# A change to a kernel

A Trainium2 kernel in raw Bass. Each change is traced through the code before it is run; then its result is given, and at the end why.

## The inputs

The reference program's inputs, by name, type and shape:

~~~text
x: float32 [8, 256, 256]
ctx_1024: float32 [8, 256, 256]
g_xattn: float32 [1]
g_ffn: float32 [1]
L0_xattn_igate_w: float32 [8, 768]
L0_xattn_igate_b: float32 [8]
L0_xattn_fgate_w: float32 [8, 768]
L0_xattn_fgate_b: float32 [8]
L0_xattn_ln_scale: float32 [256]
L0_ffn_gamma1: float32 [256]
L0_ffn_Wq: float32 [256, 256]
L0_ffn_bq: float32 [256]
L0_ffn_Wdown: float32 [256, 64]
L0_ffn_bdown: float32 [64]
L0_ffn_Wup: float32 [64, 512]
L0_ffn_bup: float32 [512]
L0_ffn_Wo: float32 [256, 256]
L0_ffn_bo: float32 [256]
L0_ffn_gamma2: float32 [256]
L0_ffn_Wg: float32 [256, 8]
L0_ffn_bg: float32 [8]
L0_ffn_We: float32 [8, 256, 256]
~~~

## The kernel

This version passes the check below. Parts that the changes do not touch are left out, as marked.

~~~python
from contextlib import ExitStack
import concourse.bass as bass
from concourse import mybir
F32 = mybir.dt.float32
F32R = mybir.dt.float32r
BF16 = mybir.dt.bfloat16
F16 = mybir.dt.float16
ALU = mybir.AluOpType
ACT = mybir.ActivationFunctionType
AX = mybir.AxisListType
P = 128
MASK = 1e30
LN_EPS = 1e-5
RMS_EPS = 1e-6
CELL_EPS = 1e-6
SLOTS = ["A_cell", "B_scores", "X0", "B_max", "M0", "A_x1", "B_shift", "M1", "X1", "B_split", "A_rms",
         "B_values", "X2", "A_norm", "M2", "A_turn", "M3", "X3", "A_down", "X4", "A_q", "A_kv", "B_o", "X5",
         "B_turn_o", "M4", "B_wo", "X6", "M5", "X7", "B_rms", "M6", "B_turn_h2", "M7", "B_gate", "M8"]
class Chain:
    def __init__(self, eng, sem, base, per_round):
        self.eng, self.sem, self.base, self.per_round, self.n = eng, sem, base, per_round, 0
    def step(self, ins):
        ins.then_inc(self.sem, 1)
        self.n += 1
        assert self.n <= self.per_round
        self.eng.wait_ge(self.sem, self.base + self.n)
def at(s, step):
    return isinstance(s, int) and s == step
def wait(eng, sem, value):
    if isinstance(value, int) and value <= 0:
        return
    eng.wait_ge(sem, value)
def build(nc, x, ctx_in, g_xattn, g_ffn, igate_w, igate_b, fgate_w, fgate_b, ln_scale,
          gamma1, Wq, bq, Wdown, bdown, Wup, bup, Wo, bo, gamma2, Wg, bg, We, out):
    B, S, D = x.shape
    NH = igate_w.shape[0]
    DH = D // NH
    H = 16
    HD = D // H
    L = Wdown.shape[1]
    E = Wg.shape[1]
    NJ = S // P
    NC = D // P
    T8 = P // HD
    NG = S // T8
    R = NH * B
    VW = DH + 1
    TRI = P + S
    GP = 32 + NH
    EC = 512 // D
    NX = NJ * E // EC
    QSCALE = float(DH) ** -0.5
    HSCALE = float(HD) ** -0.5
    BIAS = {"q": (0, D), "up": (D, 2 * D), "o": (3 * D, D), "g": (4 * D, 32)}
    NB = 4 * D + 32
    assert (NJ, NC, T8, NG, R) == (2, 2, 8, 32, 64) and NX == 8 and L == 64 and NH == 8
    with ExitStack() as es:
        def sb(name, shape, dt=F32):
            return es.enter_context(nc.sbuf_tensor(name, shape, dt))
        def psum(name):
            return es.enter_context(nc.psum_tensor(name, [P, 512], F32))
        def sem(name):
            return es.enter_context(nc.semaphore(name))
        es.enter_context(nc.allow_non_contiguous_dma(reason="small vectors, once"))
        ident = sb("ident", [P, P])
# ... lines 66 to 69 left out
        block_ones = sb("block_ones", [P, P], F16)
        ones3 = sb("ones3", [3, P], BF16)
        minus_half = sb("minus_half", [P, 4])
        we_hi = sb("we_hi", [P, NC, E * D], F32R)
        we_lo = sb("we_lo", [P, NC, E * D], F32R)
# ... lines 75 to 103 left out
        bs = [sb(f"bs{i}", [P, NJ, 6]) for i in range(2)]
        mv = [sb(f"mv{i}", [P, NJ, 2]) for i in range(2)]
        rstd = [sb(f"rstd{i}", [P, NJ]) for i in range(2)]
        qt_all = sb("qt_all", [P, NC, B * S])
        ct_all = sb("ct_all", [P, NC, B * S])
        m_part = sb("m_part", [R, 3, S], BF16)
        a_t = sb("a_t", [P, NJ, R])
        en_t = sb("en_t", [P, NJ, R])
        qt = sb("qt", [P, NC, S])
        ct = sb("ct", [P, NC, S])
        vals = sb("vals", [P, NJ, NH, VW])
        m_rows = sb("m_rows", [3 * NH, S], BF16)
# ... lines 116 to 148 left out
        work = sb("work", [P, 14 * NJ * D])
        def part(k, parts=P):
            return work[0:parts, k * NJ * D:(k + 1) * NJ * D]
        xb, cb, xn = ([part(2 * k + i).rearrange("p (j d) -> p j d", j=NJ) for i in range(2)] for k in range(3))
        gates = work[0:GP, 6 * NJ * D:10 * NJ * D].rearrange("p (b s) -> p b s", b=B)
        ig, fg, row_a, row_b, row_c, row_m, en_row, zeros = (
            work[0:R, 10 * NJ * D + k * S:10 * NJ * D + (k + 1) * S] for k in range(8))
        we_raw = work[:, 0:NC * E * D].rearrange("p (c e n) -> p c e n", c=NC, e=E)
        x1, y, hn, x2, base, h2, acc, hcell, xf = (
            part(k).rearrange("p (j d) -> p j d", j=NJ) for k in range(9))
# ... lines 159 to 162 left out
        kv_all = sb("kv_all", [P, NG * T8 * 4 * H], F16)
        kv_grp = kv_all[:, :].rearrange("p (i t c) -> p i t c", i=NG, t=T8)
        bias_row = kv_all[0:1, 0:6 * NB].bitcast(F32).rearrange("p (k n) -> p k n", k=3)
        bias_part = kv_all[0:1, 6 * NB:9 * NB].bitcast(BF16).rearrange("p (k n) -> p k n", k=3)
        m_dram = nc.dram_tensor("m_dram", [3, R, S], BF16, kind="Internal").ap()
        q_dram = nc.dram_tensor("q_dram", [S, HD * 2 * H], F16, kind="Internal").ap()
        kv_dram = nc.dram_tensor("kv_dram", [S, H * 4 * H], F16, kind="Internal").ap()
        o_dram = nc.dram_tensor("o_dram", [S, D], F32, kind="Internal").ap()
        sum_dram = nc.dram_tensor("sum_dram", [S, H], F32, kind="Internal").ap()
# ... lines 172 to 175 left out
        woload = sem("woload")
        eload = sem("eload")
        bload = sem("bload")
        xin = [sem(f"xin{i}") for i in range(2)]
        cin = [sem(f"cin{i}") for i in range(2)]
        gload = sem("gload")
        mstore = sem("mstore")
        mload = sem("mload")
        vload = sem("vload")
# ... lines 185 to 195 left out
        e_hi_ready, e_lo_ready = sem("e_hi_ready"), sem("e_lo_ready")
        def pair(name):
            return [sem(f"{name}{i}") for i in range(2)]
        p_bs, p_stat, p_var, p_rstd, p_xn = pair("p_bs"), pair("p_stat"), pair("p_var"), pair("p_rstd"), pair("p_xn")
        p_qT, p_cT, p_qe, p_ce, p_g, p_ge = pair("p_qT"), pair("p_cT"), pair("p_qe"), pair("p_ce"), pair("p_g"), pair("p_ge")
        row_dve, row_act, rows_turned, rows_ready = sem("row_dve"), sem("row_act"), sem("rows_turned"), sem("rows_ready")
        m_split = sem("m_split")
        a_ready = sem("a_ready")
        mb_ready, d_ready, s_ready, c_ready = sem("mb_ready"), sem("d_ready"), sem("s_ready"), sem("c_ready")
        pv_done, o_evict = sem("pv_done"), sem("o_evict")
# ... lines 206 to 225 left out
        def steps(eng, run):
            run(0, True, False, False, False)
            run(1, True, True, False, False)
            run(2, True, True, True, False)
            run(3, True, True, True, True)
            with eng.Fori(4, B) as s:
                run(s, True, True, True, True)
            run(B, False, True, True, True)
            run(B + 1, False, False, True, True)
            run(B + 2, False, False, False, True)
        def apart(eng):
            eng.sem_inc(alone[eng.engine], 1)
        def first_steps(eng, run):
            run(0)
            with eng.Fori(1, B // 2) as i:
                run(i)
        def f32(ap):
            return ap.bitcast(F32)
        def tok(dram):
            return dram.rearrange("(j p) d -> p j d", p=P)
        k_hi, k_lo, v_hi, v_lo = (
# ... lines 247 to 251 left out
        NKV = T8 + 1
        W_LOADS = 16 * 13
        A_CHAIN, B_CHAIN, AB_POOL = 7, 7, 3
        bank_x = [bank_x0, bank_x1]
        turned = [(w0, w1, w2), (bank_m, bank_s, bank_o)]
        def kv_part(j, part):
            return kv_nat[:, j, :, :].rearrange("p r (n l) -> p (r n) l", l=2)[:, :, part]
        block = es.enter_context(nc.Block())
        @block.sync
        def _(sp):
            def first_pass(i):
                for p in range(2):
                    one = bass.ds(2 * i + p, 1)
                    wait(sp, p_xn[p], i)
                    sp.dma_start(xb[p][:, :, :], tok(x[one].rearrange("a s d -> (a s) d")))\
                      .then_inc(xin[p], 16)
                    wait(sp, p_cT[p], i)
                    sp.dma_start(cb[p][:, :, :], tok(ctx_in[one].rearrange("a s d -> (a s) d")))\
                      .then_inc(cin[p], 16)
            first_steps(sp, first_pass)
            sp.wait_ge(zeroed_dve, 1)
            for dst, src in (
                    (wq_raw[:, :, :], Wq.rearrange("(c p) n -> p c n", p=P)),
# ... lines 275 to 286 left out
            for p in range(2):
                sp.wait_ge(p_ge[p], B // 2)
            sp.dma_start(ig[:, :], gates[0:NH, :, :]).then_inc(gload, 16)
            sp.dma_start(fg[:, :], gates[32:GP, :, :]).then_inc(gload, 16)
            rows = P // H
            for c in range(NC):
                for r in range(rows):
                    sp.dma_start(wo_raw[r * H:(r + 1) * H, c, :],
                                 Wo.rearrange("(h d) n -> d h n", d=HD)[c * rows + r]).then_inc(woload, 16)
            sp.wait_ge(m_split, 1)
            sp.dma_start(m_dram.rearrange("k r s -> r k s"), m_part[:, :, :]).then_inc(mstore, 16)
            sp.wait_ge(mstore, 16)
            def load_m(b):
                wait(sp, s_ready, NH * b)
                cols = bass.ds(b * S, S)
                sp.dma_start(qt[:, :, :], qt_all[:, :, cols]).then_inc(mload, 16)
                sp.dma_start(ct[:, :, :], ct_all[:, :, cols]).then_inc(mload, 16)
                sp.dma_start(m_rows[:, :],
                             m_dram.rearrange("k (h b) s -> b (k h) s", b=B)[bass.ds(b, 1)]
                             .rearrange("a r s -> (a r) s")).then_inc(mload, 16)
                wait(sp, pv_done, NH * b)
                for j in range(NJ):
                    sp.dma_start(vals[:, j, :, 0:DH],
                                 ctx_in[bass.ds(b, 1), j * P:(j + 1) * P, :]
                                 .rearrange("a p (h e) -> (a p) h e", e=DH)).then_inc(vload, 16)
            def run(s, m, a, b, x_on, more):
                f, g, e = s - 1, s - 2, s - 3
                if m:
                    wait(sp, stat2, s)
                    sp.dma_start(xf[:, :, :], tok(x[bass.ds(s, 1)].rearrange("a s d -> (a s) d")))\
                      .then_inc(xload, 16)
                if b:
                    sp.wait_ge(o_ready, g + 1)
                    apart(sp)
                    wait(sp, o_loaded, 32 * g)
                    sp.dma_start(o_dst, o_grp[:, :].rearrange("p (i c) -> p i c", c=H)).then_inc(o_stored, 16)
                    sp.wait_ge(sum_ready, g + 1)
                    sp.dma_start(sum_dst, sum_grp[:, :].rearrange("p (i c) -> p i c", c=H)).then_inc(o_stored, 16)
                    sp.wait_ge(o_stored, 32 * (g + 1))
                    wait(sp, oT, g)
                    sp.dma_start(o_nat[:, :, :], tok(o_dram)).then_inc(o_loaded, 16)
                    sp.dma_start(sum_nat[:, :, :], tok(sum_dram)).then_inc(o_loaded, 16)
                if a:
                    if at(s, 1):
                        sp.wait_ge(grp_zeroed, 1)
                    sp.wait_ge(q_lo, f + 1)
                    apart(sp)
                    wait(sp, grp_loaded, 16 * NKV * f)
                    sp.dma_start(tok(q_dram), q_nat[:, :, :, :].rearrange("p j r c -> p j (r c)"))\
                      .then_inc(qkv_stored, 16)
                    sp.wait_ge(kv_lo, NJ * (f + 1))
                    sp.dma_start(tok(kv_dram), kv_nat[:, :, :, :].rearrange("p j r c -> p j (r c)"))\
                      .then_inc(qkv_stored, 16)
                    sp.wait_ge(qkv_stored, 32 * (f + 1))
                    wait(sp, values, f)
                    for t in range(T8):
                        sp.dma_start(kv_grp[t * H:(t + 1) * H, :, t, :], kv_src[t]).then_inc(grp_loaded, 16)
                    sp.dma_start(q_grp[:, :, :], q_src).then_inc(grp_loaded, 16)
                if x_on:
                    sp.wait_ge(mix_acc, NX * EC * (e + 1))
                    sp.dma_start(tok(out[bass.ds(e, 1)].rearrange("a s d -> (a s) d")), acc[:, :, :])\
                      .then_inc(stored, 16)
                if more:
                    load_m(s + 1)
            load_m(0)
            sp.wait_ge(bias_ready, 1)
            sp.dma_start(bias3[:, :], bias_part[:, :, :]).then_inc(bload, 16)
            run(0, True, False, False, False, True)
# ... lines 355 to 365 left out
        def _(pool):
            n = 0
            def made(ins):
                nonlocal n
                ins.then_inc(const_chain, 1)
                n += 1
            for buf, v in ((gw_raw, 0.0), (gb_col, 0.0)):
                pool.memset(buf[:, :], v).then_inc(zeroed, 1) if buf is gb_col else made(pool.memset(buf[:, :], v))
            for buf, v in ((ident, 0.0), (neg_ident, 0.0), (ident_bf, 0.0), (mask_bf, 0.0),
                           (block_ones, 1.0), (ones3, 1.0), (minus_half, -0.5), (zeros, 0.0)):
                made(pool.memset(buf[:, :], v))
            made(pool.memset(head_sel[:, :, :], 0.0))
            pool.wait_ge(const_chain, n)
# ... lines 379 to 394 left out
            pool.wait_ge(const_chain, n)
            pool.memset(vals[:, :, :, :], 1.0).then_inc(consts, 1)
            def first_pass(i):
                for p in range(2):
                    pool.wait_ge(p_stat[p], i + 1)
                    wait(pool, p_xn[p], i)
                    apart(pool)
                    pool.tensor_scalar(rstd[p][:, :], mv[p][:, :, 1], LN_EPS, None, ALU.add).then_inc(p_var[p], 1)
                    pool.wait_ge(p_var[p], i + 1)
                    pool.tensor_tensor(rstd[p][:, :], rstd[p][:, :], minus_half[:, 0:NJ], ALU.pow)\
                        .then_inc(p_rstd[p], 1)
            first_steps(pool, first_pass)
            def run(s, m, a, b, x_on):
                f, g = s - 1, s - 2
                ch_a, ch_b = Chain(pool, a_pool, AB_POOL * f, AB_POOL), Chain(pool, b_pool, AB_POOL * g, AB_POOL)
                for slot in SLOTS:
                    if slot == "A_cell":
                        if a:
                            wait(pool, hm_read, f)
                            apart(pool)
                            pool.tensor_copy(en_b[:, :, :], en_t[:, :, bass.ds(f, NH, B)]).then_inc(en_ready, 1)
                        if m:
                            wait(pool, d_ready, NH * s)
                            apart(pool)
                            pool.tensor_copy(a_b[:, :, :], a_t[:, :, bass.ds(s, NH, B)]).then_inc(a_ready, 1)
                        if at(s, 0):
                            pool.wait_ge(bload, 16)
                            pool.memset(kv_all[:, :].bitcast(mybir.dt.uint32), 0).then_inc(grp_zeroed, 1)
                        if a:
                            pool.wait_ge(stat1, f + 1)
                            apart(pool)
                            ch_a.step(pool.tensor_scalar(fpw[:, 0, :], fmv[:, :, 1], LN_EPS, None, ALU.add))
                            pool.tensor_tensor(frs[:, 0, :], fpw[:, 0, :], minus_half[:, 0:NJ], ALU.pow)\
                                .then_inc(rs_a, 1)
                    if slot == "A_rms" and a:
                        pool.wait_ge(rs_a, f + 1)
                        pool.wait_ge(stat2, f + 1)
                        apart(pool)
                        ch_a.step(pool.tensor_scalar(fpw[:, 0, :], fmv[:, :, 1], LN_EPS, None, ALU.add))
                        apart(pool)
                        ch_a.step(pool.tensor_scalar(fpw[:, 1, :], fmv[:, :, 1], 1.0 + RMS_EPS, LN_EPS * RMS_EPS,
                                                     ALU.mult, ALU.add))
                        pool.tensor_tensor(frs[:, :, :], fpw[:, :, :],
                                           minus_half[:, :].rearrange("p (a b) -> p a b", a=2), ALU.pow)\
                            .then_inc(rs_b, 1)
                        pool.wait_ge(rs_b, f + 1)
                    if slot == "B_split" and b:
                        pool.wait_ge(e_hi, g + 1)
                        wait(pool, values, g)
                        pool.tensor_tensor(prob_lo[:, :], prob[:, :], prob_hi[:, :], ALU.subtract)\
                            .then_inc(e_lo, 1)
                    if slot == "B_rms" and b:
                        pool.wait_ge(stat3, g + 1)
                        wait(pool, h2_ready, g)
                        ch_b.step(pool.tensor_tensor(gpw[:, :], gmv[:, :, 0], gmv[:, :, 0], ALU.mult))
                        ch_b.step(pool.tensor_tensor(gpw[:, :], gpw[:, :], gmv[:, :, 1], ALU.add))
                        apart(pool)
                        ch_b.step(pool.tensor_scalar(gpw[:, :], gpw[:, :], RMS_EPS, None, ALU.add))
                        pool.tensor_tensor(grs[:, :], gpw[:, :], minus_half[:, 0:NJ], ALU.pow).then_inc(rs_c, 1)
                    if slot == "B_turn_h2" and a:
                        wait(pool, x2_ready, f)
                        apart(pool)
                        for j in range(NJ):
                            pool.tensor_scalar(y[:, j, :], x1[:, j, :], fmv[:, j, 0:1], frs[:, 0, j:j + 1],
                                               ALU.subtract, ALU.mult).then_inc(y_ready, 1)
            pool.wait_ge(rows_ready, 2)
            pool.wait_ge(e_hi_ready, 1)
            for c in range(NC):
                ins = pool.tensor_tensor(we_lo[:, c, :], we_raw[:, c, :, :].rearrange("p e n -> p (e n)"),
                                         f32(we_hi[:, c, :]), ALU.subtract)
            ins.then_inc(e_lo_ready, 1)
            steps(pool, run)
        @block.scalar
        def _(act):
# ... lines 469 to 473 left out
                             (gf_col[:, :], g_ffn.rearrange("(a n) -> a n", a=1).to_broadcast([P, 1])),
                             (ls_row[:, :], ln_scale.rearrange("(a n) -> a n", a=1).to_broadcast([P, D]))):
                act.dma_start(dst, src).then_inc(gwload, 16)
            act.wait_ge(gwload, 16 * 7)
            act.activation(tx_col[:, :], gx_col[:, :], ACT.Tanh).then_inc(tanh_ready, 1)
            act.activation(tf_col[:, :], gf_col[:, :], ACT.Tanh).then_inc(tanh_ready, 1)
            act.wait_ge(gw_turned, 1)
            act.activation(gw_t[:, :, :].rearrange("p k g -> p (k g)"), bank_x0[:, 0:2 * NC * GP], ACT.Copy)\
               .then_inc(gw_ready, 1)
            def first_pass(i):
                for p in range(2):
                    cols = bass.ds((2 * i + p) * S, S)
                    act.wait_ge(p_qT[p], i + 1)
                    act.activation(qt_all[:, :, cols],
                                   turned[p][0][:, :].rearrange("p (c s) -> p c s", c=NC), ACT.Copy)\
                       .then_inc(p_qe[p], 1)
                    act.wait_ge(p_g[p], i + 1)
                    act.activation(gates[:, bass.ds(2 * i + p, 1), :].rearrange("p a s -> p (a s)"),
                                   turned[p][2][0:GP, 0:S], ACT.Identity, bias=gb_col[:, 0:1])\
                       .then_inc(p_ge[p], 1)
            first_steps(act, first_pass)
            act.wait_ge(gload, 32)
            for c in range(NC):
                act.dma_start(we_raw[:, c, :, :], We.rearrange("e (c p) n -> c p e n", p=P)[c])\
                   .then_inc(eload, 16)
            act.wait_ge(row_dve, 1)
            act.activation(row_b[:, :], row_a[:, :], ACT.Exp, scale=-1.0).then_inc(row_act, 1)
            act.wait_ge(row_act, 1)
            act.activation(row_c[:, :], row_b[:, :], ACT.Ln, bias=1.0).then_inc(row_act, 1)
            act.wait_ge(row_dve, 6)
            act.activation(en_row[:, :], row_a[:, :], ACT.Exp, scale=-1.0).then_inc(row_act, 1)
            act.wait_ge(rows_turned, 1)
            act.activation(a_t[:, :, :].rearrange("p j r -> p (j r)"), w0[:, 0:NJ * R], ACT.Copy)\
               .then_inc(rows_ready, 1)
            act.activation(en_t[:, :, :].rearrange("p j r -> p (j r)"), w0[:, NJ * R:2 * NJ * R], ACT.Copy,
                           bias=CELL_EPS)\
               .then_inc(rows_ready, 1)
            def split_weights():
                act.wait_ge(eload, 16 * NC)
                for c in range(NC):
                    ins = act.activation(we_hi[:, c, :], we_raw[:, c, :, :].rearrange("p e n -> p (e n)"), ACT.Copy)
                ins.then_inc(e_hi_ready, 1)
                act.wait_ge(wload, W_LOADS)
                act.wait_ge(woload, 16 * NC * P // H)
                act.activation(wq_hi[:, :, :].rearrange("p c (d h) -> p c d h", h=H),
                               wq_raw[:, :, :].rearrange("p c (h d) -> p c d h", d=HD), ACT.Copy)
                act.activation(wo_hi[:, :, :], wo_raw[:, :, :], ACT.Copy)
                for k in range(2):
                    act.activation(wd_hi[:, :, k, :], wd_raw[:, :, :], ACT.Copy)
                act.activation(wg_hi[:, :, :], wg_raw[:, :, :], ACT.Copy)
                for k, order in enumerate(("p (h a d) -> p a d h", "p (h a d) -> p a h d")):
                    ins = act.activation(wu_hi[:, :].rearrange("p (r c a) -> p a r c", a=2, c=H)[:, k],
                                         wu_raw[:, :].rearrange(order, a=2, d=HD)[:, k], ACT.Copy)
                ins.then_inc(w_hi_ready, 1)
            def run(s, m, a, b, x_on):
                f, g, e = s - 1, s - 2, s - 3
                for slot in SLOTS:
# ... lines 531 to 548 left out
                    if slot == "A_kv" and a:
                        for j in range(NJ):
                            act.wait_ge(kv_done, NJ * f + j + 1)
                            act.activation(kv_part(j, 0), (w0, w1)[j][:, :], ACT.Copy).then_inc(kv_hi, 1)
                    if slot[0] == "M" and m:
                        h = int(slot[1:])
                        if h in (NH // 2 + 1, NH):
                            k = 0 if h < NH else 1
                            act.wait_ge(pv_done, NH * s + (k + 1) * NH // 2)
                            wait(act, hm_read, s)
                            act.activation(hm[:, :, k * NH // 2:(k + 1) * NH // 2, :],
# ... lines 560 to 568 left out
                                           bias=a_b[:, 0, h:h + 1], scale=-1.0)
                            act.activation(decay[:, h % 2, S:TRI], bank_m[:, S:TRI], ACT.Exp,
                                           bias=a_b[:, 1, h:h + 1], scale=-1.0).then_inc(d_ready, 1)
                    if slot == "B_scores" and b:
                        act.wait_ge(sc_done, g + 1)
                        wait(act, scT, g)
                        act.activation(sc_sb[:, :], w2[:, :], ACT.Copy).then_inc(sc_copied, 1)
                    if slot == "B_shift" and b:
                        act.wait_ge(shifted, g + 1)
# ... lines 578 to 581 left out
                    if slot == "B_values" and b:
                        act.wait_ge(sums, g + 1)
                        wait(act, o_stored, 32 * g)
                        act.activation(sum_grp[:, :], w1[0:T8, :], ACT.Copy).then_inc(sum_ready, 1)
                        act.wait_ge(values, g + 1)
                        act.activation(o_grp[:, :], w0[:, :], ACT.Copy).then_inc(o_ready, 1)
                    if slot == "B_turn_o" and b:
                        act.wait_ge(oT, g + 1)
# ... lines 590 to 598 left out
                    if slot == "B_turn_h2":
# ... lines 600 to 607 left out
                        if a:
# ... lines 609 to 611 left out
                            act.wait_ge(stat2, f + 1)
                            act.activation(x1_old[:, :, :], x1[:, :, :], ACT.Copy).then_inc(x1_kept, 1)
                    if slot == "B_gate" and b:
                        act.wait_ge(lg_ready, g + 1)
                        act.activation(lg[:, :, :], lg[:, :, :], ACT.Exp).then_inc(eg_ready, 1)
            split_weights()
            steps(act, run)
        @block.vector
        def _(dve):
# ... lines 621 to 625 left out
            dve.wait_ge(tanh_ready, 2)
            dve.tensor_scalar(lst_row[:, :], ls_row[:, :], tx_col[:, 0:1], None, ALU.mult).then_inc(scale_ready, 1)
            dve.wait_ge(scale_ready, 1)
            def first_pass(i):
                for p in range(2):
                    dve.wait_ge(xin[p], 16 * (i + 1))
                    for j in range(NJ):
                        ins = dve.bn_stats(bs[p][:, j, :], xb[p][:, j, :])
                    ins.then_inc(p_bs[p], 1)
                    dve.wait_ge(p_bs[p], i + 1)
                    apart(dve)
                    for j in range(NJ):
                        ins = dve.bn_aggr(mv[p][:, j, :], bs[p][:, j, :])
                    ins.then_inc(p_stat[p], 1)
                    dve.wait_ge(p_rstd[p], i + 1)
                    wait(dve, p_qT[p], i)
                    for j in range(NJ):
                        ins = dve.tensor_scalar(xn[p][:, j, :], xb[p][:, j, :], mv[p][:, j, 0:1],
                                                rstd[p][:, j:j + 1], ALU.subtract, ALU.mult)
                    ins.then_inc(p_xn[p], 1)
                    dve.wait_ge(p_cT[p], i + 1)
                    dve.tensor_copy(ct_all[:, :, bass.ds((2 * i + p) * S, S)],
                                    turned[p][1][:, :].rearrange("p (c s) -> p c s", c=NC)).then_inc(p_ce[p], 1)
            first_steps(dve, first_pass)
            rows = Chain(dve, row_dve, 0, 6)
            dve.wait_ge(gload, 32)
            rows.step(dve.scalar_tensor_tensor(out=row_a[:, :], in0=fg[:, :], scalar=-1.0, in1=fg[:, :],
                                               op0=ALU.mult, op1=ALU.max))
            dve.wait_ge(row_act, 2)
            rows.step(dve.scalar_tensor_tensor(out=row_a[:, :], in0=fg[:, :], scalar=0.0, in1=row_c[:, :],
                                               op0=ALU.min, op1=ALU.subtract))
            rows.step(dve.tensor_tensor_scan(row_b[:, :], row_a[:, :], zeros[:, :], 0.0, ALU.add, ALU.add))
            rows.step(dve.tensor_tensor(row_c[:, :], ig[:, :], row_b[:, :], ALU.subtract))
            rows.step(dve.tensor_tensor_scan(row_m[:, :], row_c[:, :], row_c[:, :], -3.0e38, ALU.max, ALU.max))
            rows.step(dve.tensor_tensor(row_a[:, :], row_b[:, :], row_m[:, :], ALU.add))
# ... lines 661 to 664 left out
            parts.step(dve.tensor_tensor(fg[:, :], row_b[:, :], m_part[:, 1, :], ALU.subtract))
            dve.tensor_copy(m_part[:, 2, :], fg[:, :]).then_inc(m_split, 1)
            dve.wait_ge(wload, W_LOADS)
            for k, order in enumerate(("p (h a d) -> p a d h", "p (h a d) -> p a h d")):
# ... lines 669 to 677 left out
            dve.tensor_copy(bias_part[:, 2, :], bias_row[:, 0, :]).then_inc(bias_ready, 1)
            def split_weights():
                dve.wait_ge(w_hi_ready, 1)
                for c in range(NC):
                    dve.tensor_tensor(wq_lo[:, c, :].rearrange("p (d h) -> p d h", h=H),
                                      wq_raw[:, c, :].rearrange("p (h d) -> p d h", d=HD),
                                      f32(wq_hi[:, c, :]).rearrange("p (d h) -> p d h", h=H), ALU.subtract)
                dve.tensor_tensor(wo_lo[:, :, :], wo_raw[:, :, :], f32(wo_hi[:, :, :]), ALU.subtract)
                for k in range(2):
                    dve.tensor_tensor(wd_lo[:, :, k, :], wd_raw[:, :, :], f32(wd_hi[:, :, k, :]), ALU.subtract)
                dve.tensor_tensor(wg_lo[:, :, :], wg_raw[:, :, :], f32(wg_hi[:, :, :]), ALU.subtract)
                for k, order in enumerate(("p (h a d) -> p a d h", "p (h a d) -> p a h d")):
                    ins = dve.tensor_tensor(
                        wu_lo[:, :].rearrange("p (r c a) -> p a r c", a=2, c=H)[:, k],
                        wu_raw[0:L, :].rearrange(order, a=2, d=HD)[:, k],
                        f32(wu_hi[0:L, :]).rearrange("p (r c a) -> p a r c", a=2, c=H)[:, k], ALU.subtract)
                ins.then_inc(w_lo_ready, 1)
            def stats(ch, src, done, index, bn, mean_var):
                for j in range(NJ):
                    ins = dve.bn_stats(bn[:, j, :], src[:, j, :])
                ch.step(ins)
                apart(dve)
                for j in range(NJ):
                    ins = dve.bn_aggr(mean_var[:, j, :], bn[:, j, :])
                ins.then_inc(done, 1)
            def run(s, m, a, b, x_on):
                f, g, e = s - 1, s - 2, s - 3
                ch_a, ch_b = Chain(dve, a_chain, A_CHAIN * f, A_CHAIN), Chain(dve, b_chain, B_CHAIN * g, B_CHAIN)
                for slot in SLOTS:
# ... lines 707 to 821 left out
                    if slot == "B_gate" and b:
# ... lines 823 to 825 left out
                        dve.tensor_tensor(lg[:, :, :], logits, gmax[:, :].unsqueeze(2).to_broadcast([P, NJ, E]),
                                          ALU.subtract).then_inc(lg_ready, 1)
                        dve.wait_ge(eg_ready, g + 1)
                        ch_b.step(dve.tensor_reduce(gmax[:, :], lg[:, :, :], AX.X, ALU.add))
# ... lines 830 to 852 left out
        def _(pe):
            def split_mm(dst, a_hi, a_lo, b_hi, b_lo, start, stop):
                pe.matmul(dst, a_hi, b_hi, start=start, stop=False, skip_group_check=True)
                pe.matmul(dst, a_hi, b_lo, start=False, stop=False, skip_group_check=True)
                return pe.matmul(dst, a_lo, b_hi, start=False, stop=stop, skip_group_check=True)
            def bias_mm(dst, name):
                off, size = BIAS[name]
                return pe.matmul(dst, ones3[:, :], bias3[:, off:off + size], start=False, stop=True,
                                 skip_group_check=True)
# ... lines 862 to 868 left out
            def first_pass(i):
                for p in range(2):
                    pe.wait_ge(cin[p], 16 * (i + 1))
                    wait(pe, p_ce[p], i)
                    for c in range(NC):
                        for j in range(NJ):
                            ins = pe.transpose(turned[p][1][:, c * S + j * P:c * S + (j + 1) * P],
                                               cb[p][:, j, c * P:(c + 1) * P], ident[:, :])
                    ins.then_inc(p_cT[p], 1)
                    pe.wait_ge(p_xn[p], i + 1)
                    wait(pe, p_qe[p], i)
                    for c in range(NC):
                        for j in range(NJ):
                            ins = pe.transpose(turned[p][0][:, c * S + j * P:c * S + (j + 1) * P],
                                               xn[p][:, j, c * P:(c + 1) * P], ident[:, :])
                    ins.then_inc(p_qT[p], 1)
                    pe.wait_ge(p_qe[p], i + 1)
                    pe.wait_ge(p_ce[p], i + 1)
                    wait(pe, p_ge[p], i)
                    cols = bass.ds((2 * i + p) * S, S)
                    for k in range(2 * NC):
                        src = (qt_all if k < NC else ct_all)[:, k % NC, cols]
                        ins = pe.matmul(turned[p][2][0:GP, 0:S], gw_t[:, k, :], src,
                                        start=(k == 0), stop=(k == 2 * NC - 1))
                    ins.then_inc(p_g[p], 1)
# ... lines 894 to 1076 left out
_INS = ["x", "ctx_1024", "g_xattn", "g_ffn", "L0_xattn_igate_w", "L0_xattn_igate_b", "L0_xattn_fgate_w",
# ... lines 1078 to 1080 left out
def kernel(**inputs):
# ... lines 1082 to 1086 left out
    for name in _INS:
        a = np.ascontiguousarray(inputs[name])
        arrays[f"in_{name}"] = a
        args.append(nc.dram_tensor(f"in_{name}", a.shape, mybir.dt.from_np(a.dtype), kind="ExternalInput").ap())
    out = nc.dram_tensor("out", arrays["in_x"].shape, F32, kind="ExternalOutput").ap()
# ... lines 1092 to 1095 left out
~~~

## The check

Each version is built for the chip and then run in the instruction-level simulator with its race detector on. The run must end, and the outputs must be finite and agree with the reference within bounds. A version can fail by a data race, a semaphore race, a deadlock, NaN or inf, wrong values, a read of memory that it has not written, or a refusal by the build. The simulator fills memory that was never written with NaN and refuses most reads of bytes that still belong to an earlier tile.

## Change 1, to the kernel above

~~~diff
--- before.py
+++ after.py
@@ -149,10 +149,10 @@
         work = sb("work", [P, 14 * NJ * D])
         def part(k, parts=P):
             return work[0:parts, k * NJ * D:(k + 1) * NJ * D]
-        xb, cb, xn = ([part(2 * k + i).rearrange("p (j d) -> p j d", j=NJ) for i in range(2)] for k in range(3))
-        gates = work[0:GP, 6 * NJ * D:10 * NJ * D].rearrange("p (b s) -> p b s", b=B)
-        ig, fg, row_a, row_b, row_c, row_m, en_row, zeros = (
-            work[0:R, 10 * NJ * D + k * S:10 * NJ * D + (k + 1) * S] for k in range(8))
+        x_all, c_all = (w[:, :, :].bitcast(F32).rearrange("p c n -> p (c n)")
+                        .rearrange("p (b j d) -> p b j d", b=B, j=NJ) for w in (we_hi, we_lo))
+        xn = [part(8 + i).rearrange("p (j d) -> p j d", j=NJ) for i in range(2)]
+        gates = work[0:GP, 10 * NJ * D:14 * NJ * D].rearrange("p (b s) -> p b s", b=B)
         we_raw = work[:, 0:NC * E * D].rearrange("p (c e n) -> p c e n", c=NC, e=E)
         x1, y, hn, x2, base, h2, acc, hcell, xf = (
             part(k).rearrange("p (j d) -> p j d", j=NJ) for k in range(9))
@@ -163,6 +163,10 @@
         kv_all = sb("kv_all", [P, NG * T8 * 4 * H], F16)
         kv_grp = kv_all[:, :].rearrange("p (i t c) -> p i t c", i=NG, t=T8)
         bias_row = kv_all[0:1, 0:6 * NB].bitcast(F32).rearrange("p (k n) -> p k n", k=3)
+        rows0 = NG * T8 * 4 * H - 8 * 2 * S
+        ig, fg, row_a, row_b, row_c, row_m, en_row, zeros = (
+            kv_all[0:R, rows0 + 2 * k * S:rows0 + 2 * (k + 1) * S].bitcast(F32) for k in range(8))
+        assert 9 * NB <= rows0
         bias_part = kv_all[0:1, 6 * NB:9 * NB].bitcast(BF16).rearrange("p (k n) -> p k n", k=3)
         m_dram = nc.dram_tensor("m_dram", [3, R, S], BF16, kind="Internal").ap()
         q_dram = nc.dram_tensor("q_dram", [S, HD * 2 * H], F16, kind="Internal").ap()
@@ -259,16 +263,22 @@
         block = es.enter_context(nc.Block())
         @block.sync
         def _(sp):
-            def first_pass(i):
-                for p in range(2):
-                    one = bass.ds(2 * i + p, 1)
-                    wait(sp, p_xn[p], i)
-                    sp.dma_start(xb[p][:, :, :], tok(x[one].rearrange("a s d -> (a s) d")))\
-                      .then_inc(xin[p], 16)
-                    wait(sp, p_cT[p], i)
-                    sp.dma_start(cb[p][:, :, :], tok(ctx_in[one].rearrange("a s d -> (a s) d")))\
-                      .then_inc(cin[p], 16)
-            first_steps(sp, first_pass)
+            def load_qk(b):
+                cols = bass.ds(b * S, S)
+                sp.dma_start(qt[:, :, :], qt_all[:, :, cols]).then_inc(mload, 16)
+                sp.dma_start(ct[:, :, :], ct_all[:, :, cols]).then_inc(mload, 16)
+            def load_max(b):
+                sp.dma_start(m_rows[:, :],
+                             m_dram.rearrange("k (h b) s -> b (k h) s", b=B)[bass.ds(b, 1)]
+                             .rearrange("a r s -> (a r) s")).then_inc(mload, 16)
+            def load_v(b):
+                for j in range(NJ):
+                    sp.dma_start(vals[:, j, :, 0:DH],
+                                 ctx_in[bass.ds(b, 1), j * P:(j + 1) * P, :]
+                                 .rearrange("a p (h e) -> (a p) h e", e=DH)).then_inc(vload, 16)
+            for b in range(B):
+                sp.dma_start(x_all[:, b], tok(x[b])).then_inc(xin[b % 2], 16)
+                sp.dma_start(c_all[:, b], tok(ctx_in[b])).then_inc(cin[b % 2], 16)
             sp.wait_ge(zeroed_dve, 1)
             for dst, src in (
                     (wq_raw[:, :, :], Wq.rearrange("(c p) n -> p c n", p=P)),
@@ -288,27 +298,13 @@
                 sp.wait_ge(p_ge[p], B // 2)
             sp.dma_start(ig[:, :], gates[0:NH, :, :]).then_inc(gload, 16)
             sp.dma_start(fg[:, :], gates[32:GP, :, :]).then_inc(gload, 16)
+            load_qk(0)
+            load_v(0)
             rows = P // H
             for c in range(NC):
                 for r in range(rows):
                     sp.dma_start(wo_raw[r * H:(r + 1) * H, c, :],
                                  Wo.rearrange("(h d) n -> d h n", d=HD)[c * rows + r]).then_inc(woload, 16)
-            sp.wait_ge(m_split, 1)
-            sp.dma_start(m_dram.rearrange("k r s -> r k s"), m_part[:, :, :]).then_inc(mstore, 16)
-            sp.wait_ge(mstore, 16)
-            def load_m(b):
-                wait(sp, s_ready, NH * b)
-                cols = bass.ds(b * S, S)
-                sp.dma_start(qt[:, :, :], qt_all[:, :, cols]).then_inc(mload, 16)
-                sp.dma_start(ct[:, :, :], ct_all[:, :, cols]).then_inc(mload, 16)
-                sp.dma_start(m_rows[:, :],
-                             m_dram.rearrange("k (h b) s -> b (k h) s", b=B)[bass.ds(b, 1)]
-                             .rearrange("a r s -> (a r) s")).then_inc(mload, 16)
-                wait(sp, pv_done, NH * b)
-                for j in range(NJ):
-                    sp.dma_start(vals[:, j, :, 0:DH],
-                                 ctx_in[bass.ds(b, 1), j * P:(j + 1) * P, :]
-                                 .rearrange("a p (h e) -> (a p) h e", e=DH)).then_inc(vload, 16)
             def run(s, m, a, b, x_on, more):
                 f, g, e = s - 1, s - 2, s - 3
                 if m:
@@ -347,8 +343,15 @@
                     sp.dma_start(tok(out[bass.ds(e, 1)].rearrange("a s d -> (a s) d")), acc[:, :, :])\
                       .then_inc(stored, 16)
                 if more:
-                    load_m(s + 1)
-            load_m(0)
+                    sp.wait_ge(s_ready, NH * (s + 1))
+                    load_qk(s + 1)
+                    load_max(s + 1)
+                    sp.wait_ge(pv_done, NH * (s + 1))
+                    load_v(s + 1)
+            sp.wait_ge(m_split, 1)
+            sp.dma_start(m_dram.rearrange("k r s -> r k s"), m_part[:, :, :]).then_inc(mstore, 16)
+            sp.wait_ge(mstore, 16)
+            load_max(0)
             sp.wait_ge(bias_ready, 1)
             sp.dma_start(bias3[:, :], bias_part[:, :, :]).then_inc(bload, 16)
             run(0, True, False, False, False, True)
@@ -418,6 +421,12 @@
                             apart(pool)
                             pool.tensor_copy(a_b[:, :, :], a_t[:, :, bass.ds(s, NH, B)]).then_inc(a_ready, 1)
                         if at(s, 0):
+                            pool.wait_ge(e_hi_ready, 1)
+                            for c in range(NC):
+                                ins = pool.tensor_tensor(we_lo[:, c, :],
+                                                         we_raw[:, c, :, :].rearrange("p e n -> p (e n)"),
+                                                         f32(we_hi[:, c, :]), ALU.subtract)
+                            ins.then_inc(e_lo_ready, 1)
                             pool.wait_ge(bload, 16)
                             pool.memset(kv_all[:, :].bitcast(mybir.dt.uint32), 0).then_inc(grp_zeroed, 1)
                         if a:
@@ -458,11 +467,6 @@
                             pool.tensor_scalar(y[:, j, :], x1[:, j, :], fmv[:, j, 0:1], frs[:, 0, j:j + 1],
                                                ALU.subtract, ALU.mult).then_inc(y_ready, 1)
             pool.wait_ge(rows_ready, 2)
-            pool.wait_ge(e_hi_ready, 1)
-            for c in range(NC):
-                ins = pool.tensor_tensor(we_lo[:, c, :], we_raw[:, c, :, :].rearrange("p e n -> p (e n)"),
-                                         f32(we_hi[:, c, :]), ALU.subtract)
-            ins.then_inc(e_lo_ready, 1)
             steps(pool, run)
         @block.scalar
         def _(act):
@@ -474,6 +478,9 @@
                              (gf_col[:, :], g_ffn.rearrange("(a n) -> a n", a=1).to_broadcast([P, 1])),
                              (ls_row[:, :], ln_scale.rearrange("(a n) -> a n", a=1).to_broadcast([P, D]))):
                 act.dma_start(dst, src).then_inc(gwload, 16)
+            for c in range(NC):
+                act.dma_start(we_raw[:, c, :, :], We.rearrange("e (c p) n -> c p e n", p=P)[c])\
+                   .then_inc(eload, 16)
             act.wait_ge(gwload, 16 * 7)
             act.activation(tx_col[:, :], gx_col[:, :], ACT.Tanh).then_inc(tanh_ready, 1)
             act.activation(tf_col[:, :], gf_col[:, :], ACT.Tanh).then_inc(tanh_ready, 1)
@@ -492,10 +499,6 @@
                                    turned[p][2][0:GP, 0:S], ACT.Identity, bias=gb_col[:, 0:1])\
                        .then_inc(p_ge[p], 1)
             first_steps(act, first_pass)
-            act.wait_ge(gload, 32)
-            for c in range(NC):
-                act.dma_start(we_raw[:, c, :, :], We.rearrange("e (c p) n -> c p e n", p=P)[c])\
-                   .then_inc(eload, 16)
             act.wait_ge(row_dve, 1)
             act.activation(row_b[:, :], row_a[:, :], ACT.Exp, scale=-1.0).then_inc(row_act, 1)
             act.wait_ge(row_act, 1)
@@ -508,11 +511,14 @@
             act.activation(en_t[:, :, :].rearrange("p j r -> p (j r)"), w0[:, NJ * R:2 * NJ * R], ACT.Copy,
                            bias=CELL_EPS)\
                .then_inc(rows_ready, 1)
+            act.wait_ge(eload, 16 * NC)
+            for p in range(2):
+                act.wait_ge(p_xn[p], B // 2)
+                act.wait_ge(p_cT[p], B // 2)
+            for c in range(NC):
+                ins = act.activation(we_hi[:, c, :], we_raw[:, c, :, :].rearrange("p e n -> p (e n)"), ACT.Copy)
+            ins.then_inc(e_hi_ready, 1)
             def split_weights():
-                act.wait_ge(eload, 16 * NC)
-                for c in range(NC):
-                    ins = act.activation(we_hi[:, c, :], we_raw[:, c, :, :].rearrange("p e n -> p (e n)"), ACT.Copy)
-                ins.then_inc(e_hi_ready, 1)
                 act.wait_ge(wload, W_LOADS)
                 act.wait_ge(woload, 16 * NC * P // H)
                 act.activation(wq_hi[:, :, :].rearrange("p c (d h) -> p c d h", h=H),
@@ -569,6 +575,8 @@
                                            bias=a_b[:, 0, h:h + 1], scale=-1.0)
                             act.activation(decay[:, h % 2, S:TRI], bank_m[:, S:TRI], ACT.Exp,
                                            bias=a_b[:, 1, h:h + 1], scale=-1.0).then_inc(d_ready, 1)
+                        if h == 2 and at(s, 0):
+                            split_weights()
                     if slot == "B_scores" and b:
                         act.wait_ge(sc_done, g + 1)
                         wait(act, scT, g)
@@ -614,7 +622,6 @@
                     if slot == "B_gate" and b:
                         act.wait_ge(lg_ready, g + 1)
                         act.activation(lg[:, :, :], lg[:, :, :], ACT.Exp).then_inc(eg_ready, 1)
-            split_weights()
             steps(act, run)
         @block.vector
         def _(dve):
@@ -630,17 +637,18 @@
                 for p in range(2):
                     dve.wait_ge(xin[p], 16 * (i + 1))
                     for j in range(NJ):
-                        ins = dve.bn_stats(bs[p][:, j, :], xb[p][:, j, :])
+                        ins = dve.bn_stats(bs[p][:, j, :], x_all[:, 2 * i + p, j, :])
                     ins.then_inc(p_bs[p], 1)
                     dve.wait_ge(p_bs[p], i + 1)
                     apart(dve)
                     for j in range(NJ):
                         ins = dve.bn_aggr(mv[p][:, j, :], bs[p][:, j, :])
                     ins.then_inc(p_stat[p], 1)
+                for p in range(2):
                     dve.wait_ge(p_rstd[p], i + 1)
                     wait(dve, p_qT[p], i)
                     for j in range(NJ):
-                        ins = dve.tensor_scalar(xn[p][:, j, :], xb[p][:, j, :], mv[p][:, j, 0:1],
+                        ins = dve.tensor_scalar(xn[p][:, j, :], x_all[:, 2 * i + p, j, :], mv[p][:, j, 0:1],
                                                 rstd[p][:, j:j + 1], ALU.subtract, ALU.mult)
                     ins.then_inc(p_xn[p], 1)
                     dve.wait_ge(p_cT[p], i + 1)
@@ -873,8 +881,9 @@
                     for c in range(NC):
                         for j in range(NJ):
                             ins = pe.transpose(turned[p][1][:, c * S + j * P:c * S + (j + 1) * P],
-                                               cb[p][:, j, c * P:(c + 1) * P], ident[:, :])
+                                               c_all[:, 2 * i + p, j, c * P:(c + 1) * P], ident[:, :])
                     ins.then_inc(p_cT[p], 1)
+                for p in range(2):
                     pe.wait_ge(p_xn[p], i + 1)
                     wait(pe, p_qe[p], i)
                     for c in range(NC):
@@ -882,6 +891,7 @@
                             ins = pe.transpose(turned[p][0][:, c * S + j * P:c * S + (j + 1) * P],
                                                xn[p][:, j, c * P:(c + 1) * P], ident[:, :])
                     ins.then_inc(p_qT[p], 1)
+                for p in range(2):
                     pe.wait_ge(p_qe[p], i + 1)
                     pe.wait_ge(p_ce[p], i + 1)
                     wait(pe, p_ge[p], i)
~~~

### Trace

1. Hunks in order.
 - Views: `x_all`, `c_all` lie over `we_hi`, `we_lo`; `xn` moves to parts 8 and 9, `gates` to parts 10 to 13 of `work`.
 - The eight row buffers move from `work` to the tail of `kv_all`.
 - SP: the throttled `first_pass` becomes sixteen unthrottled DMAs on `xin[0..1]`, `cin[0..1]`; `load_m` splits into `load_qk`, `load_max`, `load_v`, with the first q/c and value loads issued earlier.
 - Pool: the `we_lo` subtraction moves into slot A_cell at s=0.
 - ACT: `we_raw` loads move to the start, the `we_hi` copy goes ahead of the steps, and the remaining `split_weights()` moves into slot M2 at s=0.
 - DVE and PE: `first_pass` reads `x_all`, `c_all`, and its p loops are divided.

2. Sizes. The asserts give NJ=2, NC=2, R=64, NH=8, so B=8. D=NC*P=256, S=256, EC=2, and NX=8 gives E=8. `we_hi` holds 2*8*256=4096 words per partition; `x_all` needs 8*2*256=4096. They match, with b=7 ending exactly at the end. `xn` covers words 4096 to 5120 of `work`, `gates` 5120 to 7168, and `we_raw` 0 to 4096. These are disjoint, so the early `we_raw` load touches neither.

3. Rows in `kv_all`. Its length is 32*8*4*16=16384 F16 elements, and rows0=16384-4096=12288. NB=1056, so 9*NB=9504, below 12288. Each row takes 512 F16, which is 256 F32. The bias views do not overlap the rows.
 Does Pool's memset of all `kv_all` hit live rows? Pool first waits `rows_ready` 2, which follows `rows_turned` and ACT's copies, and then `bload` 16. SP issues that bias DMA after `m_split` and `bias_ready`. The row chain on DVE and its printed readers are therefore finished. This closes.

4. The bulk loads. The new SP code is:
 `for b in range(B):`
 `sp.dma_start(x_all[:, b], tok(x[b])).then_inc(xin[b % 2], 16)`
 `sp.dma_start(c_all[:, b], tok(ctx_in[b])).then_inc(cin[b % 2], 16)`
 No wait stands between the DMAs. `xin[0]` receives 16 from each of b=0,2,4,6, all possibly in flight together; likewise `xin[1]` from b=1,3,5,7, and both `cin` semaphores.
 The removed code had `wait(sp, p_xn[p], i)` before each x load and `wait(sp, p_cT[p], i)` before each context load. Those protected buffer reuse, but also kept at most one DMA outstanding per semaphore. Buffer reuse is gone, since each b has its own slice; the second function remains in question.

5. The waits run by hand. DVE: `dve.wait_ge(xin[p], 16 * (i + 1))`.
 - i=0, p=0: wait for 16, then read `x_all[:, 0]`. The increments of b=0, 2, 4 and 6 can all contribute.
 - i=1, p=0: wait for 32, then read `x_all[:, 2]`. Contributions from b=4 and b=6 can stand in for missing ones.
 - i=3, p=0: wait for 64. All four DMAs are needed, so only this last wait is exact.
 PE does the same with `pe.wait_ge(cin[p], 16 * (i + 1))` before its transposes of `c_all[:, 2 * i + p]`.

6. Could queue order close it? All sixteen are issued by SP on one queue. The Trainium skill's page on DMA states that each DMA spreads over up to 16 engines that finish independently, and that two DMAs in flight sharing one semaphore can satisfy an intermediate threshold before the earlier one has landed. Engine 0 may post +1 for b=0 and b=2 while engine 15 has posted nothing. Completion is not FIFO per issuing engine. Queue order therefore does not close it.
 Do other waits force it? DVE and PE have no other wait for these loads. Nothing on SP blocks until `zeroed_dve`, after all sixteen are issued. The suspicion holds: the wait value 16 has several possible sources.

7. Divided loops: a deadlock? At trip i PE transposes c for p=0,1, then xn for p=0,1, then does the gate matmuls. DVE makes both statistics, then xn[0], waits `p_cT[0]` (already possible), then xn[1]. ACT takes `p_qT[0]`, waits `p_g[0]`; PE reaches it after `p_xn[1]`, which needs no ACT event of that trip. After `p_ge[0]` ACT evicts p=1 and PE finishes `p_g[1]`. At i=1 and i=3 the `p_ce`, `p_qe`, `p_qT` thresholds have been reached by the previous trip. There is no cycle.

8. Reuse of `we_hi` and `we_lo`. ACT waits `p_xn[p]` and `p_cT[p]` at B // 2 = 4 before writing `we_hi`. Those counts follow all DVE reads of `x_all` and all PE reads of `c_all`. Pool writes `we_lo` only after `e_hi_ready`. This closes.

9. Early `load_qk(0)` and `load_v(0)`. Both follow `p_ge` at 4 on each p. That follows PE's gate matmuls, which waited `p_qe` and `p_ce`, so `qt_all` and `ct_all` are complete. Pool's memset of `vals` precedes its `first_pass` in program order, and each core works through its instructions in order, so `p_rstd` leads on to the load. This closes. The `mload` total is still 48 per step and `vload` 32; their consumers are left out.

10. `split_weights()` in M2 on ACT. DVE's `split_weights` waits `w_hi_ready`. Where DVE calls it, and what ACT's M2 waits for, are left out. If DVE called it before the steps, ACT's M2 could depend on DVE's work for head 0; the printed lines do not show this, so nothing rests on it. Moving `e_lo_ready` into Pool's s=0 waits only on ACT work done before the steps, and on `bload` afterwards, so it closes.

11. Weighing. The certain fault is the shared counting on `xin` and `cin`: intermediate thresholds with four unordered DMA increments each. It is present on every schedule and met first, at the first DVE or PE wait. The accompanying unordered read of `x_all` and `c_all` is its consequence, a data race if classified by memory. The left-out position of DVE's weight split is only a possibility. The forecast is that the race detector rejects the semaphore use.

Verdict before the run: it fails with a semaphore race (chance of passing: 14 in 100).

### Result

The version was refused by the build.

~~~text
AssertionError: a register-held lhsT / LDWEIGHTS address is not supported with float32 operands
  line 860, in build: @block.tensor
  line 904, in _: first_steps(pe, first_pass)
  line 245, in first_steps: run(i)
  line 883, in first_pass: ins = pe.transpose(turned[p][1][:, c * S + j * P:c * S + (j + 1) * P],
~~~

## Trying a fix

The build refuses a float32 lhsT, or LDWEIGHTS, whose address is held in a register. Its lines run from 904 through 245, `run(i)` inside `eng.Fori(1, B // 2)`, to the transpose at 883. The change replaced the static `cb[p]` by `c_all[:, 2 * i + p, j, ...]`. With `run(0)` the address is a constant; inside the loop `i` is a register, so the stationary operand moves with it. The transposes of `xn[p]` and the gate matmuls keep static stationary operands. A repair can make that index a build-time number while keeping all the batches resident. `first_steps` is the printed place for it: the call on line 904 is left out. The refusal also hid the fault of steps 4 to 6, four DMAs in flight per semaphore on `xin` and `cin`. Constant indices allow one semaphore per batch, so that is mended as well.

~~~diff
--- before.py
+++ after.py
@@ -181,6 +181,6 @@
         eload = sem("eload")
         bload = sem("bload")
-        xin = [sem(f"xin{i}") for i in range(2)]
-        cin = [sem(f"cin{i}") for i in range(2)]
+        xin = [sem(f"xin{i}") for i in range(B)]
+        cin = [sem(f"cin{i}") for i in range(B)]
         gload = sem("gload")
         mstore = sem("mstore")
@@ -241,6 +241,5 @@
             eng.sem_inc(alone[eng.engine], 1)
         def first_steps(eng, run):
-            run(0)
-            with eng.Fori(1, B // 2) as i:
+            for i in range(B // 2):
                 run(i)
         def f32(ap):
@@ -278,6 +277,6 @@
                                  .rearrange("a p (h e) -> (a p) h e", e=DH)).then_inc(vload, 16)
             for b in range(B):
-                sp.dma_start(x_all[:, b], tok(x[b])).then_inc(xin[b % 2], 16)
-                sp.dma_start(c_all[:, b], tok(ctx_in[b])).then_inc(cin[b % 2], 16)
+                sp.dma_start(x_all[:, b], tok(x[b])).then_inc(xin[b], 16)
+                sp.dma_start(c_all[:, b], tok(ctx_in[b])).then_inc(cin[b], 16)
             sp.wait_ge(zeroed_dve, 1)
             for dst, src in (
@@ -636,5 +635,5 @@
             def first_pass(i):
                 for p in range(2):
-                    dve.wait_ge(xin[p], 16 * (i + 1))
+                    dve.wait_ge(xin[2 * i + p], 16)
                     for j in range(NJ):
                         ins = dve.bn_stats(bs[p][:, j, :], x_all[:, 2 * i + p, j, :])
@@ -877,5 +876,5 @@
             def first_pass(i):
                 for p in range(2):
-                    pe.wait_ge(cin[p], 16 * (i + 1))
+                    pe.wait_ge(cin[2 * i + p], 16)
                     wait(pe, p_ce[p], i)
                     for c in range(NC):
~~~

Four unrolled trips give every `c_all` slice a constant address, and each load wait then counts exactly one DMA. The waits between the engines keep their values. The patch adds 12 semaphores to a total that is partly left out. The larger risk is the one of step 10: if DVE splits the weights before its steps, ACT's move into M2 may deadlock. A left-out user of `xin` or `cin` is less likely. Passing is somewhat more likely than not. Chance of passing: 62 in 100.

The patched version was refused by the build.

~~~text
DOES NOT COMPILE: [INTERNAL_ERROR] [NCC_INLA001] Unhandled exception with message: === BIR verification failed ===
Reason: Instruction output is consumed by FP32r matmult I-3212 but is not rounded to FP32r
Instruction: I-52
Opcode: DMACopy
Instruction Source: (DMACopy: I-52)Source Kernel "kernel:"File "kernel.py",line 279
Output index: 0
Argument AP:
Access Pattern: [[4096,128],[256,2],[1,256]]
Offset: 0
Memory Location: {we_hi}@SB<0,20640>(128x16384)#Internal DebugInfo: <we_hi||[128, 2, 2048]>
[cut]
~~~

### A second try, on top of the first

The register address no longer stops the build, so that part of the first try was right; a refusal it hid now shows, and the semaphore mend has not yet run. FP32r matmul I-3212 consumes `we_hi`, which DMA I-52, line 279, writes unrounded. Line 279 is the load into `x_all`, which the change laid over `we_hi`, an F32R tensor; bitcasting the view does not change the location, and the later ACT copy does not excuse the DMA. Offset 0 with 2 runs of 256 is batch 0. `c_all` over `we_lo` has the same slip; the message is cut. The repair needs 4096 plain F32 words for each. `qt_all` and `ct_all` have NC * B * S = 4096. With j in the place of c, batch b covers exactly the columns that its own transposed result later overwrites.

~~~diff
--- before.py
+++ after.py
@@ -150,6 +150,5 @@
         def part(k, parts=P):
             return work[0:parts, k * NJ * D:(k + 1) * NJ * D]
-        x_all, c_all = (w[:, :, :].bitcast(F32).rearrange("p c n -> p (c n)")
-                        .rearrange("p (b j d) -> p b j d", b=B, j=NJ) for w in (we_hi, we_lo))
+        x_all, c_all = (w[:, :, :].rearrange("p j (b d) -> p b j d", b=B) for w in (qt_all, ct_all))
         xn = [part(8 + i).rearrange("p (j d) -> p j d", j=NJ) for i in range(2)]
         gates = work[0:GP, 10 * NJ * D:14 * NJ * D].rearrange("p (b s) -> p b s", b=B)
~~~

No printed DMA then writes an F32R location. ACT overwrites `qt_all` for a batch after `p_qT`, which follows the DVE reads through `p_xn`; DVE overwrites `ct_all` after `p_cT`, which follows the PE transposes. Other batches stay disjoint, and no space is added. The risks left are the semaphore total, another refusal behind the cut message, and the left-out call of DVE's weight split against ACT's in M2. Together they leave a modest margin in favour. Chance of passing: 66 in 100.

The patched version passed the check.

The pass bears out both refusals as cured for the check: constant slices, and loads kept out of `we_hi` and `we_lo`. The printed message names only `we_hi`, so the same refusal for `c_all` over `we_lo` is inferred. The semaphore per batch was never run alone, so the race is not proven; nor did the patched version run on a chip. Given up is the rolled first pass on four engines. ACT's waits on `p_xn` and `p_cT` before `we_hi` no longer guard reuse and could go.

## Why change 1 failed

The Trainium skill's TensorE page gives a transpose as `out = in.T @ identity` and a matmul as `lhsT.T @ rhs`, so the data is the stationary operand. Before the change that operand was `cb[p]`, with `p` a Python integer. The gate matmul keeps its register offset `cols` in `src`, the moving operand.

The second rule comes from the second message: what a DMA from a kernel input writes into a tensor that an FP32r matmul consumes has to be written rounded to FP32r. A DMA of raw float32 words does not round them, and `bitcast(F32)` changes only the view. The build charged the DMA although the ACT copy rewrites all of `we_hi` after the first pass, so a correct order of reuse did not satisfy it. Before the change, the printed writers of `we_hi` and `we_lo` were the ACT copy and the Pool subtraction, both compute instructions with an F32R output.

On a chip. The build refuses this version, so no program exists and nothing reaches a chip.

The trace in hindsight. No step tested operand legality. Step 5 quotes `c_all[:, 2 * i + p]` but uses it only for load timing, and step 7 checks only waits. The printed `with eng.Fori(1, B // 2) as i` and the removed static `cb[p]` showed the new combination.

Steps 2 and 8 checked the size and the reuse of `we_hi` and `we_lo`, but not who may write them: `sb("we_hi", [P, NC, E * D], F32R)` was printed, and a DMA had become a writer.

Steps 4 to 6 counted the shared semaphores correctly, and the DMA page supports that hazard, but no run shows it: the build stopped first, and the first try already gave each batch its own semaphore. Step 11 was wrong to call it the fault met first. Step 10 was right to rest nothing on the left-out place of DVE's weight split: the patched version passes with ACT's split in M2.

To carry over. When a change replaces per-parity buffers by one tensor indexed with a `Fori` variable, check each TensorE read: a register-held address is refused by this build for a float32 stationary operand, and a transpose's data is that operand. When it lays a DMA destination over an F32R tensor that matmuls consume, check the rounding too: a bitcast view does not supply it.
